# A change to a kernel

A Trainium2 kernel in raw Bass for eight cores. Each change is traced through the code before it is run; then its result is given, and at the end why.

## The inputs

The reference program's inputs, by name, type and shape, before any split over the cores:

~~~text
L0_attn_x: float32 [8, 2048, 1024]
L0_attn_in_proj_w: float32 [3088, 1024]
L0_attn_conv_w: float32 [3072, 1, 4]
L0_attn_conv_b: float32 [3072]
L0_attn_w_base: float32 [16]
L0_attn_out_proj_w: float32 [1024, 1024]
L0_ffn_w_gate: float32 [8, 1024]
L0_ffn_w_in: float32 [8, 4096, 1024]
L0_ffn_w_out: float32 [8, 1024, 4096]
L1_attn_Wqkv: float32 [1024, 3072]
L1_attn_bqkv: float32 [3072]
L1_attn_Wout: float32 [1024, 1024]
L1_attn_bout: float32 [1024]
L1_ffn_U1: float32 [1024, 256]
L1_ffn_V1: float32 [256, 4096]
L1_ffn_b1: float32 [4096]
L1_ffn_U2: float32 [4096, 256]
L1_ffn_V2: float32 [256, 1024]
L1_ffn_b2: float32 [1024]
~~~

## The kernel

This version passes the check below. Parts that the changes do not touch are left out, as marked.

~~~python
import math
import contextlib
import numpy as np
import ml_dtypes
import concourse.bass as bass
import concourse.mybir as mybir
from concourse.bass_utils import run_bass_kernel_spmd
F32 = mybir.dt.float32
BF16 = mybir.dt.bfloat16
AF = mybir.ActivationFunctionType
ALU = mybir.AluOpType
AX = mybir.AxisListType
BF = ml_dtypes.bfloat16
NCORES = 8
T = 2048
D = 1024
NT = T // 128
ND = D // 128
NPAIR = 8
KB = 1024
TW = 3968
def alibi_slopes(n_heads=16):
    def pow2(n):
        start = 2 ** (-(2 ** -(math.log2(n) - 3)))
        return [start ** i for i in range(n)]
    assert math.log2(n_heads).is_integer()
    return np.asarray(pow2(n_heads), dtype=np.float32)
# ... lines 28 to 39 left out
    sl = alibi_slopes(16).reshape(8, 1, 2, 1).astype(np.float64)
    c["toep"] = np.exp(-sl * dist[None, :, None, :]).astype(BF)
    return c
CONST_SPECS = {
# ... lines 44 to 52 left out
EARLY = ("ident", "identf", "tri", "hblk", "dsel", "hsel", "hselT")
WEIGHT_SPECS = {
# ... lines 55 to 74 left out
class Prog:
    ARENA_BYTES = 207 * KB
    def __init__(self, nc):
        self.nc = nc
        arena = nc.alloc_sbuf_tensor("arena", [128, self.ARENA_BYTES], mybir.dt.uint8)
        self.base = nc.lookup_mloc(arena).addr
    def sb_at(self, name, shape, dtype, off):
        size = int(np.prod(shape[1:])) * (2 if dtype == BF16 else 4)
        assert off % 4 == 0 and off + size <= self.ARENA_BYTES, (name, off, size)
        return self.nc.alloc_sbuf_tensor_at(name, shape, dtype, offset=self.base + off)
class Region:
    def __init__(self, P, off, size):
        self.P = P
        self.off = off
        self.end = off + size
    def __call__(self, name, shape, dtype):
        self.off = (self.off + 31) // 32 * 32
        h = self.P.sb_at(name, shape, dtype, self.off)
        self.off += int(np.prod(shape[1:])) * (2 if dtype == BF16 else 4)
        assert self.off <= self.end, (name, self.off, self.end)
        return h
def prep_units(q):
    units = []
    for u in range(12):
        units.append(("ip", q, u))
        if u >= 1:
            units.append(("cv", q, u - 1))
        if u - 1 == 2 and q > 0:
            units.append(("tO", q, 0))
        if u - 1 == 4 and q > 0:
            units.append(("tO", q, 1))
        if u - 1 == 6:
            units.append(("tI", q, 0))
        if u - 1 == 8:
            units.append(("tI", q, 1))
    units.append(("cv", q, 11))
    if q == 0:
        units.append(("tO", q, 0))
        units.append(("tO", q, 1))
    return units
UNIT_COST = {"ip": 8.0, "cv": 4.0, "tO": 2.5, "tI": 2.5, "tY": 2.5}
# ... lines 116 to 129 left out
FILL = fill_table()
def unit_counts():
    order = prep_units(0) + [u for hp in range(NPAIR) for st in FILL[hp] for u in st]
    order.append(("tY", NPAIR - 1, 1))
    ring, bank = {}, {}
    for u in order:
        if u[0] in ("ip", "cv"):
            ring[u] = len(ring)
        else:
            bank[u] = len(bank)
    return ring, bank
RING, TBANK = unit_counts()
def expert_order():
    seq = []
    for e in range(8):
        for v in range(64):
            if e >= 1 and v == 3:
                seq += [("a", e - 1, tt) for tt in range(NT)]
            seq.append(("p", e, v))
    return seq + [("a", 7, tt) for tt in range(NT)]
EXPERTS = expert_order()
def attention_steps():
    slopes = alibi_slopes(16)
    steps = []
    for p in range(NPAIR):
        for qc in range(4):
            for kt in range(16):
                gap = max(0, kt * 128 - (qc * 512 + 511), qc * 512 - (kt * 128 + 127))
                if slopes[2 * p + 1] * gap < 200.0:
                    steps.append((p, qc, kt))
    return steps
STEPS = attention_steps()
NSTEP = len(STEPS)
U_FIRST = {}
U_LAST = {}
# ... lines 165 to 167 left out
QKV_UNITS = (("q", 0), ("k", 0), ("k", 1), ("v", 0), ("v", 1), ("k", 2), ("t", 0), ("k", 3),
             ("v", 2), ("v", 3), ("q", 1), ("t", 1), ("q", 2), ("q", 3))
def qkv_index(p, kind, b):
    return p * len(QKV_UNITS) + QKV_UNITS.index((kind, b))
def qkv_fill():
    table = [[] for _ in range(NSTEP)]
    for p in range(NPAIR - 1):
        lo, hi = U_FIRST[4 * p], U_LAST[4 * p + 3] + 1
        pieces = [(p + 1, kind, b, k) for kind, b in QKV_UNITS for k in range(4)]
        ends = [U_FIRST[4 * p + qc] + 3 for qc in range(4)]
        shares = [i for i in range(lo, hi - 2) for _ in range(4 if i in ends else 1)]
        for n, piece in enumerate(pieces):
            table[shares[n * len(shares) // len(pieces)]].append(piece)
    return table
QKV_FILL = qkv_fill()
# ... lines 183 to 201 left out
FFN_AUX, AUXI = ffn_aux()
R_STEP = {min(U_LAST[u] + 9, U_LAST[u + 1] + 1): u for u in range(31)}
def build_program():
    nc = bass.Bass("TRN2", target_bir_lowering=False)
    x_h = nc.dram_tensor("x", [T, D], F32, kind="ExternalInput").ap()
    out_h = nc.dram_tensor("out", [T, D], F32, kind="ExternalOutput").ap()
    C = {}
    for name, (shape, dt) in CONST_SPECS.items():
        C[name] = nc.dram_tensor(name, shape, dt, kind="ExternalInput").ap()
    W = {}
    for name, shape in WEIGHT_SPECS.items():
        W[name] = nc.dram_tensor(name, shape, F32, kind="ExternalInput").ap()
    den_dram = nc.dram_tensor("den", [32, 2, 512], F32, kind="Internal").ap()
    inv_dram = nc.dram_tensor("inv", [32, 2, 512], F32, kind="Internal").ap()
    spill = nc.dram_tensor("spill", [128, NT, 1024], F32, kind="Internal").ap()
    x_tiles = x_h.rearrange("(a p) d -> p a d", p=128)
    with contextlib.ExitStack() as stack:
        P = Prog(nc)
        XR, LN, CO, DY = 0, 64 * KB, 96 * KB, 105 * KB
        CH, WACC, WEV = DY, DY + 64 * KB, DY + 96 * KB
        xres = P.sb_at("xres", [128, NT, 1024], F32, XR)
        lnT = P.sb_at("lnT", [128, ND, T], BF16, LN)
        co = Region(P, CO, 9 * KB)
        ident = co("ident", [128, 128], BF16)
        identf = co("identf", [128, 128], F32)
        tri = co("tri", [128, 128], BF16)
        hblk = co("hblk", [128, 128], BF16)
        bn6 = co("bn6", [128, NT, 2, 6], F32)
        mv = co("mv", [128, NT, 2], F32)
        ve = co("ve", [128, NT], F32)
        sd = co("sd", [128, NT], F32)
        rstd = co("rstd", [128, NT], F32)
        cw = co("cw", [128, 24, 4], F32)
        cb = co("cb", [128, 24], F32)
        wbase = co("wbase", [128, 1], F32)
        bqkv = co("bqkv", [128, 24], F32)
        b1 = co("b1", [128, 32], F32)
        wA = co("wA", [128, 8, 16], BF16)
        wgT = co("wgT", [128, 8, 8], BF16)
        rbd = co("rbd", [128, 2, 128], BF16)
        tab_off = co.off
        tabs = co("tabs", [128, 4, 16, 16], F32)
        gt = Region(P, (tab_off + 31) // 32 * 32, 4 * KB)
        mo_lg = gt("mo_lg", [128, 16, 8], F32)
        mo_g1 = gt("mo_g1", [128, 16, 8], F32)
# ... lines 247 to 265 left out
        YT = P.sb_at("YT", [128, 8, T], BF16, WACC)
        pro = Region(P, WACC, 32 * KB)
        xs = pro("xs", [128, 6, 1024], F32)
        ln_tm = pro("ln_tm", [128, 2, 1024], BF16)
        ln_tm1 = P.sb_at("ln_tm1", [128, 2, 1024], BF16, WEV + 2 * KB)
        dc = Region(P, CH, 32 * KB)
        dsel = dc("dsel", [128, 8], F32)
# ... lines 273 to 303 left out
        wacc = P.sb_at("wacc", [128, 8, 1024], F32, WACC)
        ln_tm2 = P.sb_at("ln_tm2", [128, 2, 1024], BF16, WACC)
        pR = nc.alloc_psum_tensor("pR", [128, 1024], F32)
        pG = nc.alloc_psum_tensor("pG", [128, 1024], F32)
        pY = nc.alloc_psum_tensor("pY", [128, 1024], F32)
        pT = nc.alloc_psum_tensor("pT", [128, 512], F32)
        pS = nc.alloc_psum_tensor("pS", [128, 512], F32)
        pTb = pT[:, :].bitcast(BF16)
        pSb = pS[:, :].bitcast(BF16)
        tbank = [pTb, pSb]
        acc = [pY, pR, pG]
        def sem(name):
            return stack.enter_context(nc.semaphore(name))
        c_ld, w_ld, wa_ld, opw_ld = sem("c_ld"), sem("w_ld"), sem("wa_ld"), sem("opw_ld")
        xs_ld = [sem("xs_ld%d" % i) for i in range(6)]
        ipw_ld = [sem("ipw_ld%d" % i) for i in range(4)]
        xr_ld = [sem("xr_ld%d" % i) for i in range(4)]
        ch_ld = [sem("ch_ld%d" % i) for i in range(3)]
        l_st = [sem("l_st%d" % i) for i in range(4)]
        l_sq = [sem("l_sq%d" % i) for i in range(4)]
        l_nm = [sem("l_nm%d" % i) for i in range(4)]
        l_tp = [sem("l_tp%d" % i) for i in range(4)]
        l_te = [sem("l_te%d" % i) for i in range(4)]
        wp_mm, dec_pe, dec_dve, dec_act = (sem("wp_mm"), sem("dec_pe"), sem("dec_dve"),
                                           sem("dec_act"))
        zero_set, dg_set = sem("zero_set"), sem("dg_set")
        r_mm, r_ev, t_mm, t_ev = sem("r_mm"), sem("r_ev"), sem("t_mm"), sem("t_ev")
        g_mm, g_mk, g_off = sem("g_mm"), sem("g_mk"), sem("g_off")
        s_mm, s_cp = sem("s_mm"), sem("s_cp")
        y_mm, y_rd, y_tm = sem("y_mm"), sem("y_rd"), sem("y_tm")
        o_mm, o_res = sem("o_mm"), sem("o_res")
        p_mm, p_act, p_dve = sem("p_mm"), sem("p_act"), sem("p_dve")
        lg_mm, g_dd, g_q = sem("lg_mm"), sem("g_dd"), sem("g_q")
        a_mm, a_ev = sem("a_mm"), sem("a_ev")
        N_RING, N_TB = len(RING), len(TBANK)
        CT = (16, 8, 0)
        DVE_W, DVE_E, DVE_CUM, DVE_E2, DVE_D, DVE_ND, DVE_AB, DVE_TED, DVE_TAB = range(1, 10)
        PE_W, PE_AL, PE_BC, PE_ND, PE_NB, PE_TED, PE_TAB = range(1, 8)
        ACT_X, ACT_EB = 1, 2
        def dve_stats(dve, n, i, src):
            dve.bn_stats(bn6[:, i, 0, :], src[:, 0:512])
            dve.bn_stats(bn6[:, i, 1, :], src[:, 512:1024])
            dve.drain()
            dve.bn_aggr(mv[:, i, :], bn6[:, i].rearrange("p a b -> p (a b)"))
            dve.drain()
            ins = dve.tensor_scalar_add(ve[:, i:i + 1], mv[:, i, 1:2], 1e-5)
            if i % 2 == 1:
                ins.then_inc(l_st[n], 1)
        def act_root(act, n, g):
            act.wait_ge(l_st[n], g + 1)
            act.activation(sd[:, 2 * g:2 * g + 2], ve[:, 2 * g:2 * g + 2],
                           AF.Sqrt).then_inc(l_sq[n], 1)
        def dve_normalise(dve, n, g, src, dst):
            dve.wait_ge(l_sq[n], g + 1)
            dve.reciprocal(rstd[:, 2 * g:2 * g + 2], sd[:, 2 * g:2 * g + 2])
            dve.drain()
            for i in (2 * g, 2 * g + 1):
                if i >= 2:
                    dve.wait_ge(l_tp[n], i - 1)
                dve.tensor_scalar(dst[:, i % 2, :], src(i), mv[:, i, 0:1], rstd[:, i:i + 1],
                                  ALU.subtract, ALU.mult).then_inc(l_nm[n], 1)
        def pe_transpose_ln(pe, n, i, src):
            pe.wait_ge(l_nm[n], i + 1)
            if i >= 2:
                pe.wait_ge(l_te[n], i - 1)
            for k in range(ND):
                ins = pe.transpose(tbank[i % 2][:, k * 128:(k + 1) * 128],
                                   src[:, i % 2, k * 128:(k + 1) * 128], ident[:])
            ins.then_inc(l_tp[n], 1)
        def act_evac_ln(act, n, i):
            act.wait_ge(l_tp[n], i + 1)
            act.activation(lnT[:, :, i * 128:(i + 1) * 128],
                           tbank[i % 2].rearrange("p (a b) -> p a b", a=ND),
                           AF.Identity).then_inc(l_te[n], 1)
        def pe_unit(pe, unit):
            kind, q, u = unit
            if kind in ("ip", "cv"):
                r = RING[unit]
                ps = pR[:, (r % 2) * 512:(r % 2) * 512 + 512]
                if r >= 2:
                    pe.wait_ge(r_ev, r - 1)
                j, b = divmod(u, 4)
                m = q * 3 + j
                if kind == "ip":
                    pe.wait_ge(ipw_ld[m % 4], 16 * (m // 4 + 1))
                    for dt in range(ND):
                        ins = pe.matmul(ps, ipw[:, m % 4, dt, :],
                                        lnT[:, dt, b * 512:(b + 1) * 512],
                                        start=(dt == 0), stop=(dt == ND - 1))
                else:
                    pe.wait_ge(dg_set, m + 1)
                    for k in range(4):
                        ins = pe.matmul(ps, dg[:, m % 2, k, :],
                                        xraw[:, m % 2, b * 512 + k:b * 512 + k + 512],
                                        start=(k == 0), stop=(k == 3))
                ins.then_inc(r_mm, 1)
                return
            n = TBANK[unit]
            if n >= 1:
                pe.wait_ge(t_ev, n)
            if kind == "tO":
                pe.wait_ge(r_ev, RING[("cv", q, 2 * u + 1)] + 1)
                src, lo = xcO[:, :], u * 1024
            elif kind == "tI":
                pe.wait_ge(r_ev, RING[("cv", q, 4 + 2 * u + 1)] + 1)
                src, lo = xcI[:, q % 2, :], u * 1024
            else:
                pe.wait_ge(y_tm, q * 4 + 2 * u + 2)
                src, lo = Ytm[:].rearrange("p a b -> p (a b)"), u * 1024
            for k in range(8):
                ins = pe.transpose(pTb[:, k * 128:(k + 1) * 128],
                                   src[:, lo + k * 128:lo + (k + 1) * 128], ident[:])
            ins.then_inc(t_mm, 1)
        def act_unit(act, unit):
            kind, q, u = unit
            if kind in ("ip", "cv"):
                r = RING[unit]
                ps = pR[:, (r % 2) * 512:(r % 2) * 512 + 512]
                j, b = divmod(u, 4)
                m = q * 3 + j
                act.wait_ge(r_mm, r + 1)
                if kind == "ip":
                    act.activation(xraw[:, m % 2, 3 + b * 512:3 + b * 512 + 512], ps,
                                   AF.Identity).then_inc(r_ev, 1)
                else:
                    dst = (xcO[:, :], xcI[:, q % 2, :], xcX[:, q % 2, :])[j]
                    act.activation(dst[:, b * 512:(b + 1) * 512], ps, AF.Identity,
                                   bias=cb[:, CT[j] + q:CT[j] + q + 1]).then_inc(r_ev, 1)
            elif kind == "tI":
                act.wait_ge(t_mm, TBANK[unit] + 1)
                act.activation(Itm[:, q % 2, u * 8:(u + 1) * 8, :],
                               pTb.rearrange("p (a b) -> p a b", a=8),
                               AF.Identity).then_inc(t_ev, 1)
            elif kind == "tY":
                act.wait_ge(t_mm, TBANK[unit] + 1)
                act.activation(YT[:, q, u * 1024:(u + 1) * 1024], pTb,
                               AF.Identity).then_inc(t_ev, 1)
        def dve_unit(dve, unit):
            kind, q, u = unit
            if kind == "ip" and u % 4 == 0:
                m = q * 3 + u // 4
                if m >= 2:
                    last = ("cv", (m - 2) // 3, ((m - 2) % 3) * 4 + 3)
                    dve.wait_ge(r_mm, RING[last] + 1)
                ct = CT[m % 3] + q
                dve.tensor_tensor(dg[:, m % 2],
                                  ident[:, None, :].broadcast_to([128, 4, 128]),
                                  cw[:, ct, :, None].broadcast_to([128, 4, 128]),
                                  ALU.mult).then_inc(dg_set, 1)
            elif kind == "tO":
                dve.wait_ge(t_mm, TBANK[unit] + 1)
                for k, dst in ((0, Oe), (1, Od)):
                    ins = dve.tensor_tensor(
                        dst[:, q % 2, u * 8:(u + 1) * 8, :]
                        .rearrange("p t (h c) -> p t h c", h=2),
                        pTb.rearrange("p (t h c) -> p t h c", t=8, h=2),
                        tabs[:, k, u * 8:(u + 1) * 8, 2 * q:2 * q + 2][:, :, :, None]
                        .broadcast_to([128, 8, 2, 64]), ALU.mult)
                ins.then_inc(t_ev, 1)
# ... lines 463 to 513 left out
        def dve_masks(dve, s):
            dve.wait_ge(g_mm, s + 1)
            for h in range(2):
                dve.tensor_tensor(mt[:, s % 2, h],
                                  pG[:, h * 512:(h + 1) * 512]
                                  .rearrange("p (a b) -> p a b", a=4),
                                  tri[:, None, :].broadcast_to([128, 4, 128]),
                                  ALU.mult).then_inc(g_mk, 1)
        def act_offdiag(act, s):
            for h in range(2):
                act.wait_ge(g_mk, 2 * s + 1 + h)
                act.activation(goff[0:64, s % 2, h, :, 64:128],
                               pG[0:64, h * 512:(h + 1) * 512]
                               .rearrange("p (a b) -> p a b", a=4)[:, :, 64:128],
                               AF.Identity).then_inc(g_off, 1)
        def dve_state(dve, hp, t):
            k = hp * 15 + t
            dve.wait_ge(s_mm, k + 1)
            dve.tensor_tensor(rbd[:, k % 2, :], pS[:, 0:128], hblk[:],
                              ALU.mult).then_inc(s_cp, 1)
        def dve_combine(dve, s):
            hp, g = divmod(s, 4)
# ... lines 536 to 547 left out
        def pe_layer0(pe):
# ... lines 549 to 560 left out
            for k, unit in enumerate(prep_units(0)):
# ... lines 562 to 589 left out
                if k == 16:
                    pe.wait_ge(dec_dve, DVE_D)
                    for a, src in ((0, b_e), (1, b_d)):
                        for g in range(2):
                            ins = pe.transpose(
                                pY[:, a * 256 + g * 128:a * 256 + (g + 1) * 128],
                                src[:, g * 128:(g + 1) * 128], identf[:])
                    ins.then_inc(dec_pe, 1)
                if k == 20:
                    pe.wait_ge(dec_dve, DVE_AB)
                    for a, src in ((2, b_a), (3, b_b)):
                        for g in range(2):
                            ins = pe.transpose(
                                pY[:, a * 256 + g * 128:a * 256 + (g + 1) * 128],
                                src[:, g * 128:(g + 1) * 128], identf[:])
                    ins.then_inc(dec_pe, 1)
                pe_unit(pe, unit)
            pe_scores(pe, 0)
            for hp in range(NPAIR):
                for t in range(16):
                    for unit in FILL[hp][t]:
                        pe_unit(pe, unit)
                    s = hp * 4 + t // 4
                    if t % 4 == 3 and s < 31:
# ... lines 614 to 619 left out
            for tt in range(NT):
                if tt >= 2:
                    pe.wait_ge(o_res, tt - 1)
                ps = (pR, pG)[tt % 2]
                for nh in range(2):
                    for a in range(8):
                        ins = pe.matmul(ps[:, nh * 512:(nh + 1) * 512],
                                        YT[:, a, tt * 128:(tt + 1) * 128],
                                        opw[:, a, nh * 512:(nh + 1) * 512],
                                        start=(a == 0), stop=(a == 7))
                ins.then_inc(o_mm, 1)
                if tt >= 5:
                    pe_transpose_ln(pe, 1, tt - 5, ln_tm1)
        def act_layer0(act):
            for g in range(9):
                if g < 8:
                    act_root(act, 0, g)
                if g >= 1:
                    act_evac_ln(act, 0, 2 * g - 2)
                    act_evac_ln(act, 0, 2 * g - 1)
            for k, unit in enumerate(prep_units(0)):
                if k == 5:
                    act.wait_ge(dec_dve, DVE_E)
                    for m in range(4):
                        sl = slice(m * 64, (m + 1) * 64)
                        act.activation(b_d[:, sl], b2[:, sl], AF.Exp, scale=-1.0,
                                       bias=b3[:, m * 64 + 63:m * 64 + 64],
                                       accum_out=ndp[:, m:m + 1])
                        act.activation(sdo[:, sl], b2[:, sl], AF.Exp,
                                       bias=nmx[:, m:m + 1])
                    act.activation(b_e[:, :], b2[:, :], AF.Exp, scale=-1.0)
                    act.activation(b3e[:, :], b3[:, :], AF.Exp)
                    act.drain().then_inc(dec_act, 1)
                    act.wait_ge(dec_dve, DVE_CUM)
                    act.activation(eb[:, 0:32], cum[:, 1:33], AF.Exp, scale=-1.0)
                    act.activation(eb[:, 32:64], cmn[:, 0:32], AF.Exp)
                    act.drain().then_inc(dec_act, 1)
                act_unit(act, unit)
            act.wait_ge(zero_set, 1)
            act_offdiag(act, 0)
            for hp in range(NPAIR):
                for t in range(16):
                    for unit in FILL[hp][t]:
                        act_unit(act, unit)
                    s = hp * 4 + t // 4
                    if t % 4 == 3 and s < 31:
                        act_offdiag(act, s + 1)
            act_unit(act, ("tY", NPAIR - 1, 1))
            act_root(act, 1, 0)
            act_root(act, 1, 1)
            for tt in range(5, NT):
                if tt % 2 == 1:
                    act_root(act, 1, tt // 2)
                act_evac_ln(act, 1, tt - 5)
        def dve_layer0(dve):
            dve.memset(xraw[:, :, 0:3], 0.0)
            dve.memset(goff[:], 0.0)
            dve.drain().then_inc(zero_set, 1)
            for g in range(9):
                if g < 8:
                    for i in (2 * g, 2 * g + 1):
                        dve.wait_ge(xs_ld[i % 6], 16 * (i // 6 + 1))
                        dve_stats(dve, 0, i, xs[:, i % 6, :])
                if g >= 1:
                    dve_normalise(dve, 0, g - 1, lambda i: xs[:, i % 6, :], ln_tm)
            dve.wait_ge(w_ld, 80)
            dve.wait_ge(c_ld, 16 * len(EARLY))
            dve_unit(dve, ("ip", 0, 0))
            dve_unit(dve, ("ip", 0, 4))
            dve.wait_ge(wp_mm, 1)
            dve.tensor_copy(wsb[:], pY[:, 0:256]).then_inc(dec_dve, 1)
            dve.wait_ge(dec_pe, PE_W)
            dve.tensor_scalar_mul(bw[:], pG[:, 0:256], wbase[:, 0:1])
            dve.drain()
            for m in range(4):
                sl = slice(m * 64, (m + 1) * 64)
                dve.tensor_tensor_scan(b2[:, sl], bw[:, sl], bw[:, sl], 0.0,
                                       ALU.add, ALU.bypass)
            dve.drain()
            for m in range(4):
                sl = slice(m * 64, (m + 1) * 64)
                dve.tensor_tensor_scan(b3[:, sl], b2[:, sl], b2[:, sl], 1e30,
                                       ALU.min, ALU.bypass)
            dve.tensor_copy(al[:], b2[:].rearrange("p (m l) -> p m l", m=4)[:, :, 63])
            dve.reduce_max(nmx[:], b2[:].rearrange("p (m l) -> p m l", m=4), AX.X,
                           negate=True)
            dve.drain()
            dve.tensor_tensor(ew[:], al[:].rearrange("p (g c) -> p g c", g=2)[:, :, None, :]
                              .broadcast_to([128, 2, 8, 2]),
                              dsel[:, None, :, None].broadcast_to([128, 2, 8, 2]), ALU.mult)
            dve.drain().then_inc(dec_dve, 1)
            dve.memset(scr[:, 0:1], 0.0)
# ... lines 712 to 715 left out
            dve.drain()
            dve.tensor_tensor_scan(cmn[:], cum[:], cum[:], 1e30, ALU.min, ALU.bypass)
            dve.drain().then_inc(dec_dve, 1)
            dve.wait_ge(dec_pe, PE_BC)
            dve.tensor_tensor(em[:], pG[:, 288:352].rearrange("p (k t c) -> p k t c", k=4, t=8),
                              dsel[:, None, :, None].broadcast_to([128, 4, 8, 2]), ALU.mult)
            dve.drain()
            dve.reduce_sum(er[:].rearrange("p (k c) -> p k c", k=4),
                           em[:].rearrange("p k t c -> p k c t"), AX.X)
            dve.drain()
            dve.wait_ge(dec_act, ACT_X)
            dve.tensor_tensor(qn[:], ndp[:], er[:, 0:4], ALU.mult)
            dve.drain()
            dve.tensor_tensor(ew[:], qn[:].rearrange("p (g c) -> p g c", g=2)[:, :, None, :]
# ... lines 730 to 761 left out
            dve.drain()
            dve.reciprocal(inv[:], inv[:])
            dve.tensor_tensor(sdo[:].rearrange("p (m l) -> p m l", m=4),
                              sdo[:].rearrange("p (m l) -> p m l", m=4),
                              er[:, 4:8][:, :, None].broadcast_to([128, 4, 64]), ALU.mult)
            dve.drain()
            dve.tensor_tensor(b_a[:], b3e[:], inv[:], ALU.mult)
            dve.tensor_tensor(b_b[:], sdo[:], inv[:], ALU.mult)
            dve.drain().then_inc(dec_dve, 1)
            dve.wait_ge(dec_pe, PE_TED)
# ... lines 772 to 776 left out
            dve.drain().then_inc(dec_dve, 1)
            for unit in prep_units(0):
                if unit[0] == "tO":
                    dve_unit(dve, unit)
            dve_masks(dve, 0)
            for hp in range(NPAIR):
                for t in range(16):
                    for unit in FILL[hp][t]:
                        dve_unit(dve, unit)
                    s = hp * 4 + t // 4
                    if t % 4 == 3 and s < 31:
                        dve_masks(dve, s + 1)
                    if t <= 14:
                        dve_state(dve, hp, t)
                    if t % 4 == 3:
                        dve_combine(dve, s)
            for tt in range(NT):
                dve.wait_ge(o_mm, tt + 1)
                if tt % 4 == 0:
                    dve.wait_ge(xr_ld[tt // 4], 16)
                dve.tensor_tensor(xres[:, tt, :], (pR, pG)[tt % 2][:, :], xres[:, tt, :],
                                  ALU.add).then_inc(o_res, 1)
                dve.drain()
                dve_stats(dve, 1, tt, xres[:, tt, :])
                if tt % 2 == 1 and tt >= 3:
                    dve_normalise(dve, 1, tt // 2 - 1, lambda i: xres[:, i, :], ln_tm1)
            dve_normalise(dve, 1, 7, lambda i: xres[:, i, :], ln_tm1)
        def evacuated(n):
            kind, e, v = EXPERTS[n]
            if kind == "a":
                return a_ev, e * NT + v + 1
            if v < 8:
                return p_act, e * 8 + v + 1
            return p_dve, e * 56 + v - 7
        def pe_experts(pe):
            pe.wait_ge(o_res, NT)
            for n, (kind, e, v) in enumerate(EXPERTS):
                if kind == "a":
                    if v == 0:
# ... lines 816 to 824 left out
                    if e == 7 and v >= 5:
                        pe_transpose_ln(pe, 2, v - 5, ln_tm2)
                    continue
                c, dt = e * 8 + v // 8, v % 8
                if dt == 0:
                    pe.wait_ge(ch_ld[c % 3], 32 * (c // 3 + 1))
                if e == 0 and v in (2, 4, 6, 8, 10):
                    pe_transpose_ln(pe, 1, NT - 6 + v // 2, ln_tm1)
                if e == 0 and v == 14:
                    pe_logits(pe)
# ... lines 835 to 843 left out
            for i in range(NT - 5, NT):
                pe_transpose_ln(pe, 2, i, ln_tm2)
        def pe_logits(pe):
            pe.wait_ge(l_te[1], NT)
            for tt in range(NT):
                for a in range(ND):
                    ins = pe.matmul(pS[:, tt * 8:(tt + 1) * 8],
                                    lnT[:, a, tt * 128:(tt + 1) * 128], wgT[:, a, :],
                                    start=(a == 0), stop=(a == ND - 1))
            ins.then_inc(lg_mm, 1)
        def act_experts(act):
            for n, (kind, e, v) in enumerate(EXPERTS):
                if kind == "p" and v < 8:
                    act.wait_ge(p_mm, e * 64 + v + 1)
                    if e >= 1:
                        act.wait_ge(p_dve, (e - 1) * 56 + 48 + v + 1)
                    act.activation(wacc[:, v, :], acc[n % 3][:, :],
                                   AF.Identity).then_inc(p_act, 1)
                if kind == "p" and e == 0 and v in (2, 4, 6, 8, 10):
                    act_evac_ln(act, 1, NT - 6 + v // 2)
                if kind == "p" and e == 0 and v == 32:
                    act.wait_ge(g_dd, 1)
                    act.activation(mo_gs[:, 3, :], mo_gs[:, 2, :], AF.Exp).then_inc(g_q, 1)
        def dve_gates(dve, step):
            m1n, m2n, dd, qq, invd, glo = (mo_gs[:, i, :] for i in range(6))
            lg = mo_lg
            if step == 0:
                dve.wait_ge(lg_mm, 1)
                dve.tensor_copy(lg[:], pS[:, 0:128].rearrange("p (a b) -> p a b", a=16))
            elif step == 1:
                dve.reduce_max(m1n, lg[:], AX.X, negate=True)
            elif step == 2:
                dve.tensor_tensor(mo_g1[:], lg[:], m1n[:, :, None].broadcast_to([128, 16, 8]),
                                  ALU.add)
            elif step == 3:
                dve.tensor_single_scalar(mo_g1[:], mo_g1[:], 0.0, ALU.is_ge)
            elif step == 4:
                dve.scalar_tensor_tensor(mo_g2[:], mo_g1[:], -1e30, lg[:], ALU.mult, ALU.add)
            elif step == 5:
                dve.reduce_max(m2n, mo_g2[:], AX.X, negate=True)
            elif step == 6:
                dve.tensor_tensor(mo_g2[:], mo_g2[:],
                                  m2n[:, :, None].broadcast_to([128, 16, 8]), ALU.add)
                dve.tensor_tensor(dd, m1n, m2n, ALU.subtract)
                dve.drain().then_inc(g_dd, 1)
            elif step == 7:
                dve.tensor_single_scalar(mo_g2[:], mo_g2[:], 0.0, ALU.is_ge)
            elif step == 18:
                dve.wait_ge(g_q, 1)
                dve.tensor_scalar_add(invd, qq, 1.0)
            elif step == 19:
                dve.reciprocal(invd, invd)
            elif step == 20:
                dve.tensor_tensor(glo, qq, invd, ALU.mult)
                dve.tensor_tensor(mo_gates[:], mo_g1[:],
                                  invd[:, :, None].broadcast_to([128, 16, 8]), ALU.mult)
            elif step == 21:
                dve.tensor_tensor(mo_g2[:], mo_g2[:], glo[:, :, None].broadcast_to([128, 16, 8]),
                                  ALU.mult)
            elif step == 22:
                dve.tensor_tensor(mo_gates[:], mo_gates[:], mo_g2[:], ALU.add)
            else:
                return
            dve.drain()
        def dve_experts(dve):
            for n, (kind, e, v) in enumerate(EXPERTS):
                if kind == "a":
                    dve.wait_ge(a_mm, e * NT + v + 1)
                    if e >= 1:
                        dve.wait_ge(a_ev, (e - 1) * NT + v + 1)
                    dve.scalar_tensor_tensor(xres[:, v, :], acc[n % 3][:, :],
                                             mo_gates[:, v, e:e + 1], xres[:, v, :],
                                             ALU.mult, ALU.add).then_inc(a_ev, 1)
                    if e == 7:
                        dve.drain()
                        dve_stats(dve, 2, v, xres[:, v, :])
                        if v % 2 == 1 and v >= 3:
                            dve_normalise(dve, 2, v // 2 - 1, lambda i: xres[:, i, :], ln_tm2)
                    continue
                if v < 8:
                    continue
                k, dt = divmod(v, 8)
                dve.wait_ge(p_mm, e * 64 + v + 1)
                if k == 1:
                    dve.wait_ge(p_act, e * 8 + dt + 1)
                else:
                    dve.wait_ge(p_dve, e * 56 + (k - 2) * 8 + dt + 1)
                if k < 7:
                    dst = wacc[:, dt, :]
                else:
                    dst = weT[:, dt, :]
                    if e >= 1 and dt == 0:
                        dve.wait_ge(a_mm, e * NT)
                dve.tensor_tensor(dst, acc[n % 3][:, :], wacc[:, dt, :],
                                  ALU.add).then_inc(p_dve, 1)
                if e == 0 and v >= 16:
                    dve_gates(dve, v - 16)
            dve_normalise(dve, 2, 7, lambda i: xres[:, i, :], ln_tm2)
        def act_apply(act):
            act_root(act, 2, 0)
            act_root(act, 2, 1)
            for tt in range(5, NT):
                if tt % 2 == 1:
                    act_root(act, 2, tt // 2)
                act_evac_ln(act, 2, tt - 5)
            for i in range(NT - 5, NT):
                act_evac_ln(act, 2, i)
        def sp_layers(sp):
            for name, dst in zip(EARLY, (ident, identf, tri, hblk, dsel, hsel, hselT)):
                sp.dma_start(out=dst[:], in_=C[name]).then_inc(c_ld, 16)
            for i in range(NT):
                if i >= 6:
                    sp.wait_ge(l_nm[0], i - 5)
                sp.dma_start(out=xs[:, i % 6, :], in_=x_tiles[:, i, :]).then_inc(xs_ld[i % 6], 16)
            sp.wait_ge(t_mm, N_TB)
            sp.wait_ge(y_tm, 32)
            for k in range(4):
                sp.dma_start(out=xres[:, 4 * k:4 * k + 4, :],
                             in_=x_tiles[:, 4 * k:4 * k + 4, :]).then_inc(xr_ld[k], 16)
        def pool_layers(pool):
# ... lines 964 to 988 left out
        def act_small_loads(act):
            act.dma_start(out=cw[:], in_=W["cw"]).then_inc(w_ld, 16)
            act.dma_start(out=cb[:], in_=W["cb"]).then_inc(w_ld, 16)
            act.dma_start(out=wbase[:], in_=W["wbase"]).then_inc(w_ld, 16)
            act.dma_start(out=bqkv[:], in_=W["bqkv"]).then_inc(w_ld, 16)
            act.dma_start(out=b1[:], in_=W["b1"]).then_inc(w_ld, 16)
        OT = P.sb_at("OT", [128, 8, T], BF16, DY)
# ... lines 996 to 1006 left out
        ln_tm3 = lq("ln_tm3", [128, 2, 1024], BF16)
# ... lines 1008 to 1026 left out
        NU = len(QKV_UNITS)
# ... lines 1028 to 1105 left out
        def act_attention(act):
            for i in range(NSTEP):
                act.wait_ge(sc_mm, i + 1)
                if i >= 4:
                    act.wait_ge(pv_mm, i - 3)
                act.activation(eS[:, i % 4, :], pS2[i % 2][:, :], AF.Exp).then_inc(sc_ex, 1)
        def dve_inverse(dve, u):
            dve.wait_ge(dn_ld, 16 * (u + 1))
            dve.reciprocal(rct[:, u % 2, :], dent[:, u % 2, :]).then_inc(rc_set, 1)
        def dve_attention(dve):
            dve.memset(vt[:, :, :, 64:128], 0.0)
# ... lines 1117 to 1121 left out
            for i in range(NSTEP + 3):
                if i < NSTEP:
# ... lines 1124 to 1129 left out
                    dve.tensor_tensor(es, es, toep[:, p % 2, :, off:off + 512],
                                      ALU.mult).then_inc(sc_al, 1)
                    for pp, kind, b, k in QKV_FILL[i]:
                        if k == 3:
# ... lines 1134 to 1145 left out
        def sp_attention(sp):
# ... lines 1147 to 1151 left out
            for p in range(2):
                sp.wait_ge(sp_st[p], 64)
                sp.wait_ge(l_nm[2], 12 + 4 * p)
                sp.dma_start(out=toep[:, p], in_=C["toep"][p]).then_inc(t_ld[p], 16)
            for u in range(32):
# ... lines 1157 to 1184 left out
        def pool_attention(pool):
            pool.wait_ge(p_dve, 8 * 56)
            for p in range(2):
                pool.dma_start(out=wq[:, p], in_=W["Wqkv"][p]).then_inc(wq_ld[p], 16)
            pool.wait_ge(l_nm[2], NT)
            pool.wait_ge(bo_ld, 16)
            for tt in range(8):
# ... lines 1192 to 1194 left out
            for u in range(32):
# ... lines 1196 to 1203 left out
                pool.wait_ge(ib_ld[u % 2], 32 * (u // 2 + 1))
                sl = slice((u % 4) * 512, (u % 4 + 1) * 512)
                pool.tensor_tensor(OT[0:64, p, sl], stA[0:64, u % 2, :],
                                   invb[0:64, u % 2, :], ALU.mult)
                pool.tensor_tensor(OT[64:128, p, sl], stB[64:128, u % 2, :],
                                   invb[64:128, u % 2, :], ALU.mult).then_inc(u_nm, 1)
            pool.wait_ge(u_nm, 32)
            pool.dma_start(out=U1[:], in_=W["U1"]).then_inc(f_ld, 16)
# ... lines 1212 to 1214 left out
            for tt in range(8, NT):
                pool.wait_ge(sp_ld[(tt - 8) // 4], 16)
                pool.tensor_tensor(xres[:, tt, :], xres[:, tt, :], bo_b[:],
                                   ALU.add).then_inc(bo_add, 1)
        def pe_wo(pe):
            pe.wait_ge(wo_ld, 16)
            pe.wait_ge(u_ev, 32)
            for tt in range(NT):
# ... lines 1223 to 1232 left out
                ins.then_inc(w_mm, 1)
                if tt >= 5:
                    pe_transpose_ln(pe, 3, tt - 5, ln_tm3)
        def dve_wo(dve):
            for tt in range(NT):
                dve.wait_ge(w_mm, tt + 1)
                dve.wait_ge(bo_add, tt + 1)
                dve.tensor_tensor(xres[:, tt, :], acc[tt % 3][:, :], xres[:, tt, :],
                                  ALU.add).then_inc(w_res, 1)
                dve.drain()
                dve_stats(dve, 3, tt, xres[:, tt, :])
                if tt % 2 == 1 and tt >= 3:
                    dve_normalise(dve, 3, tt // 2 - 1, lambda i: xres[:, i, :], ln_tm3)
            dve_normalise(dve, 3, 7, lambda i: xres[:, i, :], ln_tm3)
        def act_wo(act):
            act_root(act, 3, 0)
            act_root(act, 3, 1)
            for tt in range(5, NT):
                if tt % 2 == 1:
                    act_root(act, 3, tt // 2)
                act_evac_ln(act, 3, tt - 5)
        V1 = P.sb_at("V1", [128, 2, 4096], BF16, DY + 32 * KB)
        U2 = P.sb_at("U2", [128, 32, 256], BF16, DY + 48 * KB)
        V2 = P.sb_at("V2", [128, 2, 1024], BF16, DY + 64 * KB)
        U1 = P.sb_at("U1", [128, 8, 256], BF16, DY + 92 * KB)
        b2_b = P.sb_at("b2_b", [128, 1024], F32, DY + 84 * KB)
        PT = P.sb_at("PT", [128, 2, T], BF16, DY)
        QT = P.sb_at("QT", [128, 2, T], BF16, DY + 8 * KB)
        Hs = P.sb_at("Hs", [128, 4, 512], BF16, DY + 16 * KB)
        qacc = [pR, pG]
        def pe_ffn_aux(pe, kind, a, b, k):
            if kind == "tr":
                pe_transpose_ln(pe, 3, a, ln_tm3)
                return
            n = AUXI[(kind, a, b)]
# ... lines 1268 to 1286 left out
        def dve_ffn_aux(dve, kind, a, b):
            n = AUXI[(kind, a, b)]
            dve.wait_ge(x_mm, n + 1)
            if kind == "u1":
                dve.tensor_copy(PT[:, b, a * 512:(a + 1) * 512],
                                pring[n % 2][:, :]).then_inc(x_ev, 1)
            else:
                dve.wait_ge(b2_add, a + 1)
                sl = slice(b * 512, (b + 1) * 512)
                dve.tensor_tensor(xres[:, a, sl], pring[n % 2][:, :], xres[:, a, sl],
                                  ALU.add).then_inc(x_ev, 1)
        def pe_ffn(pe):
# ... lines 1299 to 1308 left out
            for j in range(130):
                if j < 128:
# ... lines 1311 to 1320 left out
                    ins.then_inc(v1_mm, 1)
                    for unit in FFN_AUX[j]:
                        pe_ffn_aux(pe, *unit)
                if j >= 2:
                    tc, fs = divmod(j - 2, 32)
# ... lines 1326 to 1336 left out
        def act_ffn(act):
            act.wait_ge(u1_mm, 1)
            act.activation(PT[:, :, 0:512], pG[:, :].rearrange("p (a b) -> p a b", a=2),
                           AF.Identity).then_inc(u1_ev, 1)
            for j in range(128):
                fs = j % 32
                act.wait_ge(v1_mm, j + 1)
                if j >= 4:
                    act.wait_ge(u2_mm, j - 3)
                act.activation(Hs[:, j % 4, :], pY[:, (j % 2) * 512:(j % 2) * 512 + 512],
                               AF.Gelu_apprx_tanh, bias=b1[:, fs:fs + 1]).then_inc(v1_ge, 1)
                for unit in FFN_AUX[j]:
                    if unit[0] == "tr":
                        act_evac_ln(act, 3, unit[1])
        def dve_ffn(dve):
            for j in range(130):
                if j < 128:
                    for kind, a, b, k in FFN_AUX[j]:
                        if kind != "tr" and k == 3:
                            dve_ffn_aux(dve, kind, a, b)
                if j >= 2 and (j - 2) % 32 == 31:
                    tc = (j - 2) // 32
                    dve.wait_ge(u2_mm, j - 1)
                    dve.tensor_copy(QT[:, :, tc * 512:(tc + 1) * 512],
                                    qacc[tc % 2][:, :].rearrange("p (a b) -> p a b", a=2)
                                    ).then_inc(u2_ev, 1)
            for n in range(8):
                dve_ffn_aux(dve, "v2", 12 + n // 2, n % 2)
        def pool_ffn(pool):
            pool.wait_ge(b2_ld, 16)
            for tt in range(NT):
                pool.wait_ge(l_nm[3], tt + 1)
                pool.tensor_tensor(xres[:, tt, :], xres[:, tt, :], b2_b[:],
                                   ALU.add).then_inc(b2_add, 1)
        def sp_ffn(sp):
            for tt in range(NT):
                sp.wait_ge(x_ev, AUXI[("v2", tt, 1)] + 1)
                sp.dma_start(out=out_h[tt * 128:(tt + 1) * 128, :],
                             in_=xres[:, tt, :]).then_inc(o_st, 16)
            sp.wait_ge(o_st, 16 * NT)
        with nc.Block() as blk:
            @blk.sync
            def sync_program(sp):
                sp_layers(sp)
                sp_attention(sp)
                sp_ffn(sp)
            @blk.tensor
            def tensor_program(pe):
                pe_layer0(pe)
                pe_experts(pe)
                pe_attention(pe)
                pe_wo(pe)
                pe_ffn(pe)
            @blk.vector
            def vector_program(dve):
                dve_layer0(dve)
                dve_experts(dve)
                dve_attention(dve)
                dve_wo(dve)
                dve_ffn(dve)
            @blk.scalar
            def scalar_program(act):
                act_small_loads(act)
                act_layer0(act)
                act_experts(act)
                act_apply(act)
                act_attention(act)
                act_wo(act)
                act_ffn(act)
            @blk.gpsimd
            def gpsimd_program(pool):
                pool_layers(pool)
                pool_attention(pool)
                pool_ffn(pool)
    return nc
_PROG_CACHE = {}
def rows128(a):
    n = a.shape[0] // 128
    return np.ascontiguousarray(a.reshape((n, 128) + a.shape[1:]).swapaxes(0, 1))
def kernel(**inputs):
# ... lines 1417 to 1422 left out
    wmap = {
# ... lines 1424 to 1427 left out
        "wbase": np.tile(inp["L0_attn_w_base"], 8)[:, None],
# ... lines 1429 to 1455 left out
~~~

## The check

Each version is built for the chip and then run in the instruction-level simulator with its race detector on. The run must end, and the outputs must be finite and agree with the reference within bounds. A version can fail by a data race, a semaphore race, a deadlock, NaN or inf, wrong values, a read of memory that it has not written, or a refusal by the build. The simulator fills memory that was never written with NaN and refuses most reads of bytes that still belong to an earlier tile. The race detector takes semaphore waits and drains, with what follows from them, as order. Queue order serves between TensorE's matmuls and transposes, except in the row-tile case below; on another engine it does not order a compute instruction's write after an earlier compute instruction's read, whatever the distance. It also counts as data races, when nothing orders them, two engines on one PSUM bank and 32-partition quadrant, reads included; two matmuls from different row tiles of one tiling mode into one bank and quadrant; and two Pool instructions in which different Q7 cores both read or both write the same 16 partitions, the cores being counted from each operand's start partition. A wait on an engine's compute instruction covers its earlier compute instructions. Most reads of SBUF or PSUM bytes last written under another tensor's name are refused, padding included.

## Change 1, to the kernel above

~~~diff
--- before.py
+++ after.py
@@ -231,6 +231,7 @@
         ve = co("ve", [128, NT], F32)
         sd = co("sd", [128, NT], F32)
         rstd = co("rstd", [128, NT], F32)
+        nbias = co("nbias", [128, NT], F32)
         cw = co("cw", [128, 24, 4], F32)
         cb = co("cb", [128, 24], F32)
         wbase = co("wbase", [128, 1], F32)
@@ -321,6 +322,7 @@
         ch_ld = [sem("ch_ld%d" % i) for i in range(3)]
         l_st = [sem("l_st%d" % i) for i in range(4)]
         l_sq = [sem("l_sq%d" % i) for i in range(4)]
+        l_rs = [sem("l_rs%d" % i) for i in range(4)]
         l_nm = [sem("l_nm%d" % i) for i in range(4)]
         l_tp = [sem("l_tp%d" % i) for i in range(4)]
         l_te = [sem("l_te%d" % i) for i in range(4)]
@@ -353,15 +355,19 @@
             act.wait_ge(l_st[n], g + 1)
             act.activation(sd[:, 2 * g:2 * g + 2], ve[:, 2 * g:2 * g + 2],
                            AF.Sqrt).then_inc(l_sq[n], 1)
-        def dve_normalise(dve, n, g, src, dst):
+        def dve_scale(dve, n, g):
+            sl = slice(2 * g, 2 * g + 2)
             dve.wait_ge(l_sq[n], g + 1)
-            dve.reciprocal(rstd[:, 2 * g:2 * g + 2], sd[:, 2 * g:2 * g + 2])
-            dve.drain()
-            for i in (2 * g, 2 * g + 1):
-                if i >= 2:
-                    dve.wait_ge(l_tp[n], i - 1)
-                dve.tensor_scalar(dst[:, i % 2, :], src(i), mv[:, i, 0:1], rstd[:, i:i + 1],
-                                  ALU.subtract, ALU.mult).then_inc(l_nm[n], 1)
+            dve.reciprocal(rstd[:, sl], sd[:, sl])
+            dve.drain()
+            dve.scalar_tensor_tensor(nbias[:, sl], mv[:, sl, 0], -1.0, rstd[:, sl],
+                                     ALU.mult, ALU.mult).then_inc(l_rs[n], 1)
+        def act_normalise(act, n, i, src, dst):
+            act.wait_ge(l_rs[n], i // 2 + 1)
+            if i >= 2:
+                act.wait_ge(l_tp[n], i - 1)
+            act.activation(dst[:, i % 2, :], src, AF.Identity, bias=nbias[:, i:i + 1],
+                           scale=rstd[:, i:i + 1]).then_inc(l_nm[n], 1)
         def pe_transpose_ln(pe, n, i, src):
             pe.wait_ge(l_nm[n], i + 1)
             if i >= 2:
@@ -375,6 +381,19 @@
             act.activation(lnT[:, :, i * 128:(i + 1) * 128],
                            tbank[i % 2].rearrange("p (a b) -> p a b", a=ND),
                            AF.Identity).then_inc(l_te[n], 1)
+        def act_ln_tiles(act, n, dst):
+            for tt in range(NT):
+                if tt % 2 == 1:
+                    act_root(act, n, tt // 2)
+                    if tt >= 3:
+                        for i in (tt - 3, tt - 2):
+                            act_normalise(act, n, i, xres[:, i, :], dst)
+                if tt >= 5:
+                    act_evac_ln(act, n, tt - 5)
+        def act_ln_tail(act, n, i, dst):
+            act_evac_ln(act, n, i)
+            if i in (NT - 4, NT - 3):
+                act_normalise(act, n, i + 2, xres[:, i + 2, :], dst)
         def pe_unit(pe, unit):
             kind, q, u = unit
             if kind in ("ip", "cv"):
@@ -631,12 +650,15 @@
                 if tt >= 5:
                     pe_transpose_ln(pe, 1, tt - 5, ln_tm1)
         def act_layer0(act):
-            for g in range(9):
+            for g in range(10):
                 if g < 8:
                     act_root(act, 0, g)
-                if g >= 1:
-                    act_evac_ln(act, 0, 2 * g - 2)
-                    act_evac_ln(act, 0, 2 * g - 1)
+                if 1 <= g < 9:
+                    for i in (2 * g - 2, 2 * g - 1):
+                        act_normalise(act, 0, i, xs[:, i % 6, :], ln_tm)
+                if g >= 2:
+                    act_evac_ln(act, 0, 2 * g - 4)
+                    act_evac_ln(act, 0, 2 * g - 3)
             for k, unit in enumerate(prep_units(0)):
                 if k == 5:
                     act.wait_ge(dec_dve, DVE_E)
@@ -665,12 +687,7 @@
                     if t % 4 == 3 and s < 31:
                         act_offdiag(act, s + 1)
             act_unit(act, ("tY", NPAIR - 1, 1))
-            act_root(act, 1, 0)
-            act_root(act, 1, 1)
-            for tt in range(5, NT):
-                if tt % 2 == 1:
-                    act_root(act, 1, tt // 2)
-                act_evac_ln(act, 1, tt - 5)
+            act_ln_tiles(act, 1, ln_tm1)
         def dve_layer0(dve):
             dve.memset(xraw[:, :, 0:3], 0.0)
             dve.memset(goff[:], 0.0)
@@ -681,7 +698,7 @@
                         dve.wait_ge(xs_ld[i % 6], 16 * (i // 6 + 1))
                         dve_stats(dve, 0, i, xs[:, i % 6, :])
                 if g >= 1:
-                    dve_normalise(dve, 0, g - 1, lambda i: xs[:, i % 6, :], ln_tm)
+                    dve_scale(dve, 0, g - 1)
             dve.wait_ge(w_ld, 80)
             dve.wait_ge(c_ld, 16 * len(EARLY))
             dve_unit(dve, ("ip", 0, 0))
@@ -799,8 +816,8 @@
                 dve.drain()
                 dve_stats(dve, 1, tt, xres[:, tt, :])
                 if tt % 2 == 1 and tt >= 3:
-                    dve_normalise(dve, 1, tt // 2 - 1, lambda i: xres[:, i, :], ln_tm1)
-            dve_normalise(dve, 1, 7, lambda i: xres[:, i, :], ln_tm1)
+                    dve_scale(dve, 1, tt // 2 - 1)
+            dve_scale(dve, 1, 7)
         def evacuated(n):
             kind, e, v = EXPERTS[n]
             if kind == "a":
@@ -860,7 +877,7 @@
                     act.activation(wacc[:, v, :], acc[n % 3][:, :],
                                    AF.Identity).then_inc(p_act, 1)
                 if kind == "p" and e == 0 and v in (2, 4, 6, 8, 10):
-                    act_evac_ln(act, 1, NT - 6 + v // 2)
+                    act_ln_tail(act, 1, NT - 6 + v // 2, ln_tm1)
                 if kind == "p" and e == 0 and v == 32:
                     act.wait_ge(g_dd, 1)
                     act.activation(mo_gs[:, 3, :], mo_gs[:, 2, :], AF.Exp).then_inc(g_q, 1)
@@ -918,7 +935,7 @@
                         dve.drain()
                         dve_stats(dve, 2, v, xres[:, v, :])
                         if v % 2 == 1 and v >= 3:
-                            dve_normalise(dve, 2, v // 2 - 1, lambda i: xres[:, i, :], ln_tm2)
+                            dve_scale(dve, 2, v // 2 - 1)
                     continue
                 if v < 8:
                     continue
@@ -938,16 +955,11 @@
                                   ALU.add).then_inc(p_dve, 1)
                 if e == 0 and v >= 16:
                     dve_gates(dve, v - 16)
-            dve_normalise(dve, 2, 7, lambda i: xres[:, i, :], ln_tm2)
+            dve_scale(dve, 2, 7)
         def act_apply(act):
-            act_root(act, 2, 0)
-            act_root(act, 2, 1)
-            for tt in range(5, NT):
-                if tt % 2 == 1:
-                    act_root(act, 2, tt // 2)
-                act_evac_ln(act, 2, tt - 5)
+            act_ln_tiles(act, 2, ln_tm2)
             for i in range(NT - 5, NT):
-                act_evac_ln(act, 2, i)
+                act_ln_tail(act, 2, i, ln_tm2)
         def sp_layers(sp):
             for name, dst in zip(EARLY, (ident, identf, tri, hblk, dsel, hsel, hselT)):
                 sp.dma_start(out=dst[:], in_=C[name]).then_inc(c_ld, 16)
@@ -1242,15 +1254,10 @@
                 dve.drain()
                 dve_stats(dve, 3, tt, xres[:, tt, :])
                 if tt % 2 == 1 and tt >= 3:
-                    dve_normalise(dve, 3, tt // 2 - 1, lambda i: xres[:, i, :], ln_tm3)
-            dve_normalise(dve, 3, 7, lambda i: xres[:, i, :], ln_tm3)
+                    dve_scale(dve, 3, tt // 2 - 1)
+            dve_scale(dve, 3, 7)
         def act_wo(act):
-            act_root(act, 3, 0)
-            act_root(act, 3, 1)
-            for tt in range(5, NT):
-                if tt % 2 == 1:
-                    act_root(act, 3, tt // 2)
-                act_evac_ln(act, 3, tt - 5)
+            act_ln_tiles(act, 3, ln_tm3)
         V1 = P.sb_at("V1", [128, 2, 4096], BF16, DY + 32 * KB)
         U2 = P.sb_at("U2", [128, 32, 256], BF16, DY + 48 * KB)
         V2 = P.sb_at("V2", [128, 2, 1024], BF16, DY + 64 * KB)
@@ -1347,7 +1354,7 @@
                                AF.Gelu_apprx_tanh, bias=b1[:, fs:fs + 1]).then_inc(v1_ge, 1)
                 for unit in FFN_AUX[j]:
                     if unit[0] == "tr":
-                        act_evac_ln(act, 3, unit[1])
+                        act_ln_tail(act, 3, unit[1], ln_tm3)
         def dve_ffn(dve):
             for j in range(130):
                 if j < 128:
~~~

### Trace

**1. Hunks in order.**
- `co` gains `nbias` [128,16] F32; four `l_rs` semaphores.
- `dve_normalise` becomes `dve_scale` (writes `rstd`, `nbias`, increments `l_rs`) and `act_normalise` (reads `src`, writes `dst`, increments `l_nm` from ScalarE).
- New `act_ln_tiles` (roots, normalises 0..13, evacuations 0..10) and `act_ln_tail` (evacuates i; normalises 14 and 15 at i = 12 and 13).
- `act_layer0`: ten trips with normalise inside; layer-1 tail uses `act_ln_tiles`.
- `dve_layer0`, `dve_experts`, `dve_wo`: `dve_scale` instead of normalise.
- `act_experts`, `act_apply`, `act_wo`, `act_ffn`: the new helpers.

**2. Does `co` still fit?** Through `rstd`: 256+512+256+256+768+128+64·3 = 2368. With `nbias`, 2432; `cw` 2816, `cb` 2912, `wbase` 2916, aligned 2944, `bqkv` 3040, `b1` 3168, `wA` 3424, `wgT` 3552, `rbd` 4064, `tabs` 8160. The limit is 9216. Whether lines 247 to 265 add to `co` is not printed; the growth is 64 bytes. `gt` starts at 4064, a multiple of 32, and moves with it.

**3. Are the new operands legal?** The Trainium skill's ScalarE page lets an ACTIVATE take scale and bias as [128,1] per-partition operands; `rstd[:, i:i+1]` and `nbias[:, i:i+1]` are that, in fp32. The algebra (x·rstd − mean·rstd) is the old one. `scalar_tensor_tensor` reads three SBUF items starting at partition 0, so quadrants agree.

**4. Are `rstd` and `nbias` visible to ScalarE?** `reciprocal`, `dve.drain()`, then the `scalar_tensor_tensor` with `.then_inc(l_rs[n], 1)`. ScalarE waits `l_rs[n] >= i//2+1`, covering both writes. Overwrite in the next layer: VectorE waits `l_sq[n]`, incremented by a ScalarE root that is queued behind all earlier normalises, and a wait covers earlier instructions. Closed.

**5. Does `l_nm` from another engine still protect its users?** SP reloads `xs[i%6]` after `l_nm[0] >= i-5`. Normalise i−6 has read the slot, and it waited on `l_rs`, which follows the stats read on VectorE. `pool_ffn` waits `l_nm[3] >= tt+1` before adding into `xres[:, tt]`; the same chain holds. The expert update of `xres[:, v]` waits on `a_mm`; the PE passed `l_nm[1]` up to 16 at v = 10, well before. No race there.

**6. Is `dst` safe?** `ln_tm2` shares bytes with `wacc[:,0]`, last read by VectorE at e = 7, v = 56; `l_rs[2]` increments come later on VectorE. `ln_tm1`: the first write waits `l_rs[1] >= 1`, which follows `o_mm` waits, so PE work before is covered. Slot reuse is held by `act.wait_ge(l_tp[n], i - 1)`.

**7. Layer 0 progress.** At trip g, normalise 2g−1 needs transposes 0..2g−3; transpose 2g−3 needs `l_te >= 2g-4`, that is evacuations through 2g−5, made at trip g−1. At g = 1 nothing is needed; at g = 5, normalise 9 needs transpose 7, needing evacuation 5, made at g = 4. Trip 8 normalises 14 and 15; trip 9 evacuates them. It runs.

**8. Layer 1 progress.** In `act_ln_tiles`, tt = 3: root 1, normalise 0 and 1. tt = 5: normalise 2 needs transpose 0 (PE trip 5), normalise 3 needs transpose 1 (PE trip 6, which needs `o_res >= 5`, available). tt = 9: normalise 7 needs transpose 5 (PE trip 10), which needs evacuation 3, made at tt = 8. tt = 15: normalise 13 waits `l_tp[1] >= 12`, transpose 11. PE trip 15 ends with transpose 10, so 11 comes from `pe_experts` at e = 0, v = 2. Does that need ScalarE? It needs `l_nm[1] >= 12` (normalise 11, tt = 13) and `l_te[1] >= 10` (evacuation 9, tt = 14). Before it stand only units v = 0 and 1, the first two uses of `acc`; their waits are in left-out lines, but no evacuation of an expert unit precedes them in a ring of three. It then closes: normalise 14 at v = 4 follows transpose 12, normalise 15 at v = 6 follows transpose 13.

**9. Layer 2.** PE trips v = 5..15 give transposes 0..10, then the closing loop `for i in range(NT - 5, NT)` issues 11 with no other ScalarE need than `l_nm[2] >= 12` and `l_te[2] >= 10`, both met by tt = 14. `act_apply` then runs its tail. Closed. VectorE enters `dve_attention` earlier than before; its first memset never waited for the transposes of tiles 14 and 15, so no removed wait on them guarded it.

**10. Layer 3: where does transpose 11 come from?** `pe_wo` ends at tt = 15 with `pe_transpose_ln(pe, 3, tt - 5, ln_tm3)`, tile 10, so `l_tp[3]` stands at 11. `act_wo` now is `act_ln_tiles(act, 3, ln_tm3)`. At tt = 15 it calls `act_normalise` for 12 (needs `l_tp[3] >= 11`, met) and 13 (needs `l_tp[3] >= 12`). Tile 11 is a "tr" unit of `FFN_AUX[j]`: `act_ffn` evacuates the remaining tiles only from that list, and the PE issues the same list through `pe_ffn_aux`.

**11. Can the PE reach that unit while ScalarE stands in `act_wo`?** In `pe_ffn` the units come after `ins.then_inc(v1_mm, 1)`, so at j = 0 at the earliest, after the V1 product of j = 0. That product's input is PT, and chunk 0 of PT is written only by ScalarE: `act.activation(PT[:, :, 0:512], ...)` with `.then_inc(u1_ev, 1)`, the first work of `act_ffn`, queued behind `act_wo`. The PE's `u1_ev` wait lies in the left-out lines of `pe_ffn`, but the data dependence is printed: `u1_ev` has no other visible producer, and without that wait the base would race. Even if it were absent, ScalarE's `v1_ge` for j = 0 and 1 is behind too. Cycle: ScalarE waits for transpose 11, PE waits for `u1_ev`, whose producer follows on ScalarE.

**12. Why did the base not meet it?** There VectorE made the same `l_tp[3] >= 12` wait, while ScalarE's `act_wo` stopped at evacuation 10 and went on to `u1_ev`. The move put the wait in front of it.

**13. Weighing.** Layers 0 to 2 trace through with their orders closed. Layer 3 is expected to stop on every schedule: ScalarE at normalise 13, the PE before its first V1 product. The residual doubt is the unprinted part of `pe_ffn` and `ffn_aux`. The forecast is a deadlock.

Verdict before the run: it deadlocks (chance of passing: 5 in 100).

### Result

The version deadlocked.

~~~text
DeadlockException: Deadlock detected!
simulate(): machine quiescent with 5 timeline(s) still parked — deadlock:
  Core 0: PE waits for ACT, ACT waits for PE.
  Core 0: PE is stuck at I-15974 (EventSemaphore, just before kernel.py:1324): u1_ev (Sem205) is 0 and must be >= 1. ACT I-24023 (Activation, kernel.py:1346) would add 1, but comes 5 instructions after I-24018, where ACT is stuck.
  Core 0: ACT is stuck at I-24018 (EventSemaphore, just before kernel.py:369): l_tp3 (Sem140) is 11 and must be >= 12. PE I-15991 (Matmult, kernel.py:376) would add 1, but comes 17 instructions after I-15974, where PE is stuck; 4 more instructions would add to it.
  Core 0: DVE is stuck at I-21396 (EventSemaphore, just before kernel.py:1298): x_mm (Sem206) is 0 and must be >= 1. PE I-16172 (Matmult, kernel.py:1283) would add 1, but comes 198 instructions after I-15974, where PE is stuck; 37 more instructions would add to it.
  Core 0: PL is stuck at I-24832 (EventSemaphore, just before kernel.py:1376): l_nm3 (Sem136) is 13 and must be >= 14. ACT I-24019 (Activation, kernel.py:369) would add 1, but comes 1 instruction after I-24018, where ACT is stuck; 2 more instructions would add to it.
  Core 0: SP is stuck at I-548 (EventSemaphore, just before kernel.py:1381): x_ev (Sem207) is 0 and must be >= 4. DVE I-21397 (TensorCopy, kernel.py:1298) would add 1, but comes 1 instruction after I-21396, where DVE is stuck; 37 more instructions would add to it.
~~~

## Trying a fix

Steps 10 and 11 found this: ACT is stuck before line 369 with `l_tp3` at 11 of 12, and PE with `u1_ev` at 0. A repair must keep every wait on transpose 11 out of `act_ln_tiles`; `act_ln_tail`, already fed tile 11, can hold normalise 13.

~~~diff
--- before.py
+++ after.py
@@ -387,5 +387,5 @@
                     act_root(act, n, tt // 2)
                     if tt >= 3:
-                        for i in (tt - 3, tt - 2):
+                        for i in range(tt - 3, min(tt - 1, NT - 3)):
                             act_normalise(act, n, i, xres[:, i, :], dst)
                 if tt >= 5:
@@ -393,5 +393,5 @@
         def act_ln_tail(act, n, i, dst):
             act_evac_ln(act, n, i)
-            if i in (NT - 4, NT - 3):
+            if i in (NT - 5, NT - 4, NT - 3):
                 act_normalise(act, n, i + 2, xres[:, i + 2, :], dst)
         def pe_unit(pe, unit):
~~~

`act_wo` now ends after normalise 12 and evacuation 10, so ScalarE reaches `u1_ev`. The tails at 11, 12 and 13 normalise 13, 14 and 15, each after the transpose it needs and before the PE waits for that tile. Sixteen normalises remain per layer, in order; layers 1 and 2 pass the same tails. The remaining risk is a race or a later fault in left-out lines that the deadlock hid. Chance of passing: 88 in 100.

The patched version passed the check.

The run confirms that the cycle is gone and that no later fault was hidden behind it; the patched version was not run on a chip. The patch cures the fault. ScalarE still does every normalise. What is given up is the early place of tile 13 in layers 1 and 2 as well, where the trace found no cycle: it now queues behind evacuation 11. The "must" of the try is too strong: only the call for layer 3 had to lose its wait on transpose 11, and another repair could let the PE issue that transpose before it waits for `u1_ev`. No run tested the two hunks apart.

## Why change 1 failed

The rule is that an engine must not wait for an increment that another engine issues only after waiting for the first engine's later work. It comes from in-order queues: the normalise moved from VectorE to ScalarE, and its buffer-reuse wait `act.wait_ge(l_tp[n], i - 1)` moved with it. In the passing kernel VectorE made this wait, so ScalarE's queue stayed free to reach its `u1_ev` work. By the code's waits a chip would hang as well (not run); the Trainium skill's hang page lists unsatisfiable semaphore waits as a cause.

The trace in hindsight. Steps 10 and 11 decided it. Step 3 is false where it says `scalar_tensor_tensor` "reads three SBUF items": it reads two, `mv` and `rstd`, with -1.0 as an immediate; `nbias` is its output. Its quadrant conclusion holds.

Step 11 rested on the left-out `u1_ev` wait of `pe_ffn`, which the message confirms. Step 8 leaned on unprinted expert waits and step 9 on `dve_attention`, which is printed only in part; all engines got past layers 1 and 2, so neither stopped the run. The patched version keeps the `nbias` arithmetic and the `l_rs` handoff, and its pass settles those checks for the simulator.

To carry over. When a step with a buffer-reuse wait moves to another engine, check for each call whether the increment it needs is issued before or after the point where the incrementing engine waits for later work of the new engine; do the last tiles separately, where one loop hands over to another.
